# A change to a kernel

A Trainium2 kernel in raw Bass. Each change is traced through the code before it is run; then its result is given, and at the end why.

## The inputs

From the reference program:

~~~python
kernel_name = 'mk_flamingo_gated_d1_seqx_r8_0289f3'
~~~

The reference program's inputs, by name, type and shape:

~~~text
x: float32 [32, 64, 512]
ctx_4096: float32 [32, 64, 512]
fside_Bx32xSxS2_0: float32 [32, 32, 64, 64]
mask_BxSxS2_bk0: bool [32, 64, 64]
g_xattn: float32 [1]
g_ffn: float32 [1]
L0_xattn_Wq: float32 [512, 4096]
L0_xattn_Wk: float32 [512, 4096]
L0_xattn_Wv: float32 [512, 4096]
L0_xattn_Wo: float32 [4096, 512]
L0_ffn_weight: float32 [512, 512]
L0_ffn_bias: float32 [512]
L0_ffn_lora_A: float32 [3, 16, 512]
L0_ffn_lora_B: float32 [3, 512, 16]
L0_ffn_lora_start_indices: int32 [4]
~~~

## The kernel

This version passes the check below. Parts that the changes do not touch are left out, as marked.

~~~python
from contextlib import ExitStack
import numpy as np
import concourse.bass as bass
from concourse import mybir
F32 = mybir.dt.float32
F32R = mybir.dt.float32r
I32 = mybir.dt.int32
U8 = mybir.dt.uint8
ALU = mybir.AluOpType
ACT = mybir.ActivationFunctionType
X = mybir.AxisListType.X
P = 128
NB = 32
S = 64
D = 512
H = 32
DH = 128
NL = 3
R = 16
C = D // P
BLK = 512
BLOCKS = NB * S // BLK
PB = BLK // P
BATCHES = BLK // S
G = 4
GROUPS = BLOCKS * H // G
FIRST_GROUPS = H // G
SLOTS = BLOCKS * H
# ... lines 29 to 43 stand in the diff
def turn_at(n):
    b, s = divmod(n, H)
    if n < SLOTS and b > 0 and s in FFN_TURNS:
        return FFN, b - 1, FFN_TURNS.index(s)
    if n < SLOTS and b < BLOCKS - 1 and s in LEAD_TURNS:
# ... lines 49 to 65 left out
def piece_at(n):
# ... lines 67 to 71 left out
    if n < SLOTS and b < BLOCKS - 1 and s in LEAD_PIECES:
        return 8 * b + 4 + LEAD_PIECES.index(s), "context", LEAD_CHUNKS[LEAD_PIECES.index(s)]
    return None
PIECES = 28
# ... lines 76 to 94 stand in the diff
        if u == PAIRS - 1:
            slots[at + 3], slots[at + 4] = slots[at + 3][:2], slots[at + 3][2:]
        if n in slots:
            return u, slots[n]
# ... lines 99 to 104 stand in the diff
    if n in S_ROUNDS:
        return ROUNDS.index(n), "context", S_ROUNDS.index(n)
    return None
# ... lines 108 to 121 left out
def jobs_in(n):
    found = []
    if values_at(n):
        found += [("v", values_at(n)[0], t) for t in values_at(n)[1]]
    if output_at(n):
        found += [("o", output_at(n)[0], t) for t in output_at(n)[1]]
    if turn_at(n):
        found += [("turn", *turn_at(n))]
    if lora_at(n):
        found += [("lora", *lora_at(n))]
    if dense_at(n):
        found += [("dense", dense_at(n)[0], t) for t in dense_at(n)[1]]
    if products_at(n):
        u, products = products_at(n)
        found += [("w", u, p, t) for p, t in products]
    return found
FIRST_JOBS = [("turn", LEAD, 0, t) for t in range(PB)] + [("v", 0, t) for t in range(PB)]
END = BLOCKS - 1
LAST_JOBS = ([("dense", END - 1, t) for t in range(1, PB)] + [("o", GROUPS - 1, t) for t in range(PB)]
             + [("turn", FFN, END, 0), ("turn", FFN, END, 1), ("lora", END, 0), ("turn", FFN, END, 2),
                ("turn", FFN, END, 3), ("dense", END, 0), ("dense", END, 1), ("lora", END, 1), ("dense", END, 2),
# ... lines 143 to 149 stand in the diff
    PLACE["o", GROUPS - 1, _t] = PLACE["dense", END, _t] = ("q", "k", "s0", "s1")[_t]
    PLACE["turn", FFN, END, _t] = ("pv0", "pv1", PLACE["dense", END - 1, 2], PLACE["dense", END - 1, 3])[_t]
for _p in range(2):
    PLACE["lora", END, _p] = f"pv{_p}"
# ... lines 154 to 175 left out
def flamingo_block(nc, x, ctxt, pair_bias, mask, wq, wk, wv, wo, g_xattn, g_ffn, wf, fbias, lora_a, lora_b,
                   lora_starts, lora_const, out):
    with ExitStack() as ctx:
        def cols(i, n):
            return slice(i * n, (i + 1) * n)
        def sb(name, shape, dt=F32):
            return ctx.enter_context(nc.sbuf_tensor(name, shape, dt))
        def two(name, shape):
            return [sb(f"{name}_{p}", shape, F32R) for p in ("hi", "lo")]
        def pb(name):
            return ctx.enter_context(nc.psum_tensor(name, [P, 512], F32))
        def sem(name):
            return ctx.enter_context(nc.semaphore(name))
        xt = [two(f"xt{i}", [P, C, BLK]) for i in range(2)]
# ... lines 190 to 214 left out
        kept_gate = sb("kept_gate", [P, BLOCKS * PB])
        row_max = sb("row_max", [P, PB])
        row_sum = sb("row_sum", [P, PB])
        row_inv = sb("row_inv", [P, PB])
        row_scale = sb("row_scale", [P, PB])
# ... lines 220 to 231 stand in the diff
        minus_half = sb("minus_half", [P, PB])
        rstd = sb("rstd", [P, PB])
        ident = sb("ident", [P, P])
        g_in = sb("g_in", [P, 2])
# ... lines 236 to 242 stand in the diff
        vo_bank = [pb(f"vo_bank{i}") for i in range(2)]
        s_two = ctx.enter_context(nc.psum_tensor("s_two", [P, PB, 2, P], F32))
        pv_two = ctx.enter_context(nc.psum_tensor("pv_two", [P, PB, 2, P], F32))
# ... lines 246 to 250 left out
        raw_q_in, raw_k_in, mask_in, gate_in, g1_in, starts_in, const_in = (
            sem(f"{m}_in") for m in ("raw_q", "raw_k", "mask", "gate", "g1", "starts", "const"))
        raw_vo_in, stage_in, bias_in, lead_ct_in = (
            [sem(f"{m}_in{i}") for i in range(2)] for m in ("raw_vo", "stage", "bias", "lead_ct"))
        x_in, lead_wv_in, stored = ([sem(f"{m}{i}") for i in range(PB)] for m in ("x_in", "lead_wv_in", "stored"))
        q_ps, k_ps, s_ps, pv_ps, vo_ps = (sem(f"{m}_ps") for m in ("q", "k", "s", "pv", "vo"))
        q_hi, k_hi, turn_hi, v_hi, pt_hi, ot_hi, wq_hi, wk_hi, wv_hi, wo_hi, stage_hi, lead_ct_hi, lora_hi = (
            sem(f"{m}_hi") for m in ("q", "k", "turn", "v", "pt", "ot", "wq", "wk", "wv", "wo", "stage", "lead_ct", "lora"))
        q_lo, k_lo, v_lo, pt_lo, ot_lo, wq_lo, wk_lo, wv_lo, wo_lo, stage_lo, lead_ct_lo, lora_lo = (
            sem(f"{m}_lo") for m in ("q", "k", "v", "pt", "ot", "wq", "wk", "wv", "wo", "stage", "lead_ct", "lora"))
        wq_saved, wk_saved, wv_saved, wo_saved, wq_back, wk_back, wv_back, wo_back = (
            sem(f"w{m}_{w}") for w in ("saved", "back") for m in "qkvo")
        vo_free, v_free, ot_b, ot_sum, acc_done = sem("vo_free"), sem("v_free"), sem("ot_b"), sem("ot_sum"), sem("acc_done")
        gate_done, exp_done, var_done, pow_done, bias_done = (
            sem(f"{m}_done") for m in ("gate", "exp", "var", "pow", "bias"))
        score_b_done, score_done, max_done, shift_done, sum_done, inv_done, rscale_done, prob_done = (
            sem(f"{m}_done") for m in ("score_b", "score", "max", "shift", "sum", "inv", "rscale", "prob"))
        product_in, sums_in, weights_in = ([sem(f"{m}_in{i}") for i in range(2)] for m in ("product", "sums", "weights"))
        mix_done, mix_hi, mix_lo, mix_hi_saved, mix_lo_saved = (
# ... lines 270 to 277 stand in the diff
            return bank[:, :].rearrange("p (a b) -> p a b", a=n)
        def flat(t):
            return t.rearrange("p a b -> p (a b)")
        def f32(part):
            return part.bitcast(F32)
        def emptied(eng, job):
            if job is not None:
                who, count = EMPTIED[job]
                eng.wait_ge(v_free if who == "act" else vo_free, count)
        def wait(eng, done, count):
            if count > 0:
                eng.wait_ge(done, count)
        def bank_of(job):
            return banks[PLACE[job]]
# ... lines 292 to 297 left out
        def mm3(pe, to, left, right, first, last):
            pe.matmul(to, left[0], right[0], start=first, stop=False)
            pe.matmul(to, left[0], right[1], start=False, stop=False)
            return pe.matmul(to, left[1], right[0], start=False, stop=last)
# ... lines 302 to 306 left out
        def _(sp):
# ... lines 308 to 354 left out
            def raw_pair(n):
                i, g = n % G, n // G
                for k in range(2):
                    if i in (1, 2) and g + 1 < FIRST_GROUPS:
                        piece = 2 * (i - 1) + k
# ... lines 360 to 369 left out
            def bias(m):
                wait(sp, score_b_done, 2 * m - 2)
                load(raw_bias[m % 2][:, :, :, :].rearrange("p a b c -> p (a b c)"), pair_bias[m], bias_in[m % 2])
            def piece(z):
                if z >= PIECES:
                    return
                b, s = divmod(z, 8)
                to, done = stage[z % 2], stage_in[z % 2]
                wait(sp, stage_lo, z - 1 if z >= 4 else 0)
                if z == 2:
                    sp.wait_ge(zero_done, 1)
                    sp.dma_start(by(to, C)[:, :, 0:RANKS], lora_a).then_inc(done, 16)
# ... lines 382 to 389 stand in the diff
                    load(to[:, :], ctxt[C * (b + 1) + LEAD_CHUNKS[s - 4]], done)
            def mix_saved(r):
                sp.wait_ge(mix_hi_saved, 32 * (r + 1))
                sp.wait_ge(mix_lo_saved, 32 * (r + 1))
            def save_mixed(n, k):
                r, what, i = round_at(n)
                for part, src, split, saved in ((0, f32(mixed_hi[:, :]), mix_hi, mix_hi_saved),
                                                (1, mixed(what)[k][:, :], mix_lo, mix_lo_saved)):
                    sp.wait_ge(split, 2 * r + k + 1)
                    if what == "context":
                        sp.dma_start(ctxt_mixed[i // 2, k, i % 2, part], src).then_inc(saved, 16)
                    else:
                        sp.dma_start(wv_mixed[i // 4, k, :, i % 4 // 2, :, part, cols(i % 2, HALF)].rearrange("w p d -> p w d"),
                                     src.rearrange("p (w d) -> p w d", w=2)).then_inc(saved, 16)
            def load_weights(i):
                if i == 0:
                    sp.wait_ge(wo_lo, G * FIRST_GROUPS)
                else:
                    mix_saved(ROUNDS.index(T_ROUNDS[i - 1]))
                for k in range(2):
                    src = wv.rearrange("(g c) p d -> g c p d", c=C)[2 * (i // 4):2 * (i // 4) + 2, 2 * k + i % 4 // 2]
                    sp.dma_start(raw_vo[k][:, :].rearrange("p (g d) -> p g d", g=2),
                                 src[:, :, cols(i % 2, HALF)].rearrange("g p d -> p g d")).then_inc(weights_in[k], 16)
            def load_product(number):
                u, p = FIRST_PAIR + number // len(PRODUCTS), PRODUCTS[number % len(PRODUCTS)]
                if number < 2:
                    sp.wait_ge(vo_ps, NUMBER["v", 2 * FIRST_PAIR - 1, PB - 1] + 1)
                else:
                    v, q = FIRST_PAIR + (number - 2) // len(PRODUCTS), PRODUCTS[(number - 2) % len(PRODUCTS)]
                    sp.wait_ge(vo_ps, NUMBER["w", v, q, 1] + 1)
                if p in WEIGHT_SIDE:
                    l, c = WEIGHT_SIDE[p]
                    first = C * ((2 * u + l) % FIRST_GROUPS) + c
                    src = wv_split[first:first + 2].rearrange("c p d -> p c d")
                else:
                    mix_saved(ROUNDS.index(T_ROUNDS[4 * (u % 4) + 3]))
                    src = wv_mixed[u % 4, MIXED_SIDE[p][0], MIXED_SIDE[p][1]].rearrange("k p a d -> p k (a d)")
                sp.dma_start(f32(v_both[:, cols(number % 2, 2), :, :]).rearrange("p c a d -> p c (a d)"),
                             src).then_inc(product_in[number % 2], 16)
            def load_sums(u, p):
                if (u, p) == (FIRST_PAIR, 6):
                    sp.wait_ge(wq_lo, H)
                    sp.wait_ge(wk_lo, H)
                if p in (6, 7):
                    mix_saved(ROUNDS.index(S_ROUNDS[2 * (u // 4) - 3]))
                    if u > FIRST_PAIR:
                        sp.wait_ge(vo_ps, NUMBER["w", u - 1, 5 if p == 6 else 3, 1] + 1)
                else:
                    sp.wait_ge(vo_ps, NUMBER["w", u, 6 if p == 5 else 7, 1] + 1)
                at, (k, half) = int(p in (7, 3)), SUM_SIDE[p]
                sp.dma_start(f32(sums[:, at, :, :, :]).rearrange("p k a s -> p (k a) s"),
                             ctxt_mixed[u // 4 - 2, k, :, :, :, cols(half, HALF)].rearrange("k a p s -> p (k a) s")
                             ).then_inc(sums_in[at], 16)
            def product_loads(n):
# ... lines 444 to 447 left out
                if FIRST_PAIR <= u + 1 < PAIRS:
# ... lines 449 to 451 left out
                    if i == (5 if u + 1 == FIRST_PAIR else 6):
                        load_sums(u + 1, 6)
                        load_sums(u + 1, 7)
                    if i == 7:
# ... lines 456 to 466 stand in the diff
            def store(b, t):
                emptied(sp, ("dense", b, t))
                sp.dma_start(out[PB * b + t], acc[b % 2][:, t, :]).then_inc(stored[t], 16)
# ... lines 470 to 488 left out
            for n in range(SLOTS):
# ... lines 490 to 494 left out
                if n == 0:
                    sp.wait_ge(wv_lo, C)
                    for c in range(C):
# ... lines 498 to 505 stand in the diff
                if n > 0:
                    raw_pair(n + 1)
                product_loads(n)
                if n == LAST:
                    pair_back(SLOTS)
                at = piece_at(n)
# ... lines 512 to 518 left out
                        store(dense_at(n - 1)[0], t)
                if s == X_LOAD and b < BLOCKS - 1:
                    if b == 0:
                        sp.wait_ge(wv_lo, C)
                    for t in range(PB):
                        wait(sp, stored[t], 16 * b)
                        load(acc[(b + 1) % 2][:, t, :], x[PB * (b + 1) + t], x_in[t])
                if round_at(n - 1):
# ... lines 527 to 540 stand in the diff
                store(END, t)
            for t in range(PB):
                sp.wait_ge(stored[t], 16 * BLOCKS)
        @block.tensor
        def _(pe):
            def queries(n):
                b = n // H
                if n % H == 0:
                    emptied(pe, ("turn", LEAD, b, PB - 1))
                if n < H:
                    pe.wait_ge(wq_lo, n + 1)
# ... lines 552 to 557 stand in the diff
                mm.then_inc(q_ps, 1)
            def keys(n):
                b = n // H
# ... lines 561 to 564 left out
                wait(pe, k_lo, n)
                for c in range(C):
                    mm = mm3(pe, k_bank[:, :], parts(k_w, slice(None), c, slice(None)),
                             parts(ct[b % 2], slice(None), c, slice(None)), c == 0, c == C - 1)
                mm.then_inc(k_ps, 1)
            def first_keys(c):
# ... lines 571 to 576 left out
                mm = mm3(pe, k_bank[:, :], parts(k_w, slice(None), c, slice(None)),
# ... lines 578 to 580 left out
            def first_values(c):
                pe.wait_ge(wv_lo, c + 1)
                for t in range(PB):
                    mm = mm3(pe, bank_of(("v", 0, t))[:, :], parts(ct[0], slice(None), c, cols(t, P)),
# ... lines 585 to 587 left out
            def values(g, t):
                job, b = ("v", g, t), g // (H // G)
                if t == 0:
# ... lines 591 to 594 left out
                    if g % (H // G) == 0:
                        pe.wait_ge(stage_lo, 8 * b)
                emptied(pe, USED_LAST[job])
                for c in range(C):
# ... lines 599 to 605 stand in the diff
                    if u % 4 == 0 and p == 1:
                        pe.wait_ge(stage_lo, 8 * (u // 4))
# ... lines 608 to 613 stand in the diff
                    else:
                        c, half = CONTEXT_SIDE[p]
                        left = parts(ct[u // 4 % 2], slice(None), c + k, cols(2 * half + t, P))
                    mm = mm3(pe, bank_of(job)[:, :], left, parts(v_w, slice(None), 2 * (number % 2) + k, slice(None)),
                             k == 0, k == 1)
                mm.then_inc(vo_ps, 1)
            def products(n, k):
# ... lines 621 to 627 stand in the diff
                    pe.wait_ge(ot_lo, G * (g + 1))
                    if g < FIRST_GROUPS:
                        pe.wait_ge(wo_lo, G * (g + 1))
# ... lines 631 to 633 left out
                output_heads(g, t, range(G)).then_inc(vo_ps, 1)
            def output_heads(g, t, heads):
                for h in heads:
                    mm = mm3(pe, bank_of(("o", g, t))[:, :], parts(ot[(G * g + h) % OT_BUFS], slice(None), cols(t, P)),
# ... lines 638 to 646 left out
            def scores(n):
# ... lines 648 to 650 left out
                for m in range(PB):
                    mm = both(pe, s_two[:, m, :, :], parts(qt, slice(None), cols(m, P)), kt[:, m, :, :])
                mm.then_inc(s_ps, 1)
            def attention(n):
# ... lines 655 to 658 left out
                for t in range(PB):
                    mm = both(pe, pv_two[:, t, :, :], parts(v, slice(None), t, slice(None)), pt[:, t, :, :])
                mm.then_inc(pv_ps, 1)
            def turn(norm, b, t):
# ... lines 663 to 665 left out
                for c in range(C):
                    mm = pe.transpose(bank_of(job)[:, cols(c, P)], xn[t % 2][:, cols(c, P)], ident[:, :])
                mm.then_inc(vo_ps, 1)
            def lora_inner(b, p):
                job = ("lora", b, p)
                emptied(pe, USED_LAST[job])
                emptied(pe, ("turn", FFN, b, 2 * p + 1))
                if b == 0:
# ... lines 674 to 680 stand in the diff
                dense_rows(b, t)
                dense_lora(b, t)
            def dense_rows(b, t):
                job = ("dense", b, t)
                if t == 0:
                    pe.wait_ge(stage_lo, 8 * min(b + 1, BLOCKS - 1) + C)
                emptied(pe, USED_LAST[job])
                f_w = ct[0 if b == BLOCKS - 1 else b % 2]
                for c in range(C):
                    mm3(pe, bank_of(job)[:, :], parts(xt[b % 2], slice(None), c, cols(t, P)),
                        parts(f_w, slice(None), c, slice(None)), c == 0, False)
# ... lines 692 to 699 stand in the diff
                main_job(n, 0)
                main_job(n, 1)
                if turn_at(n):
                    turn(*turn_at(n))
# ... lines 704 to 763 left out
        def _(act):
            def hi(to, src, done, func=ACT.Copy):
                act.activation(to, src, func).then_inc(done, 1)
# ... lines 767 to 799 left out
            def values(g, t):
                job = ("v", g, t)
                wait(act, v_lo, G * (g - V_BLOCKS // 2 + 1))
                act.wait_ge(vo_ps, NUMBER[job] + 1)
                act.activation(values_f[:, v_block(g, t // 2), t % 2, :], bank_of(job)[:, :], ACT.Copy).then_inc(v_free, 1)
            def head_values(n):
                g, h = divmod(n, G)
                wait(act, pv_ps, n)
                if g < 2 * FIRST_PAIR:
                    emptied(act, ("v", g, PB - 1))
# ... lines 810 to 816 stand in the diff
            def main_job(n, k):
                if values_at(n):
                    g, tiles = values_at(n)
                    values(g, tiles[k])
            def products(n):
                u, found = products_at(n) or (None, ())
                g, half = (2 * u + 1, 1) if found else (0, 0)
                for p, t in found:
                    if p == 1:
                        act.wait_ge(v_lo, V_READ[g, half])
                        act.wait_ge(vo_ps, NUMBER["w", u, 1, t] + 1)
                        act.activation(values_f[:, v_block(g, half), t, :], bank_of(("w", u, 1, t))[:, :],
                                       ACT.Copy).then_inc(v_free, 1)
            def mixed_part(n, k):
                r, what, i = round_at(n)
                act.wait_ge(mix_done, 4 * (r + 1))
                wait(act, mix_hi_saved, 16 * (2 * r + k))
                wait(act, mix_lo, 2 * r + k)
                hi(mixed_hi[:, :], mixed(what)[k][:, :], mix_hi)
            def probabilities(n):
# ... lines 837 to 840 left out
                for r in range(2):
                    rows = cols(r, S)
# ... lines 843 to 848 left out
            def attention(n):
                if n >= OT_BUFS:
                    act.wait_ge(vo_ps, NUMBER["o", (n - OT_BUFS) // G, PB - 1] + 1)
# ... lines 852 to 856 left out
            def turn(norm, b, t):
                job = ("turn", norm, b, t)
                act.wait_ge(vo_ps, NUMBER[job] + 1)
                hi(xt[b % 2][0][:, :, cols(t, P)], by(bank_of(job), C), turn_hi)
# ... lines 861 to 870 stand in the diff
                    if b > 0 and c == LEAD_CHUNKS[0]:
                        act.wait_ge(vo_ps, NUMBER["dense", b - 1, PB - 1] + 1)
# ... lines 873 to 894 stand in the diff
                if round_at(n - 1):
                    mixed_part(n - 1, 0)
                if n > 0:
# ... lines 898 to 901 left out
                if lora_at(n):
                    lora(*lora_at(n))
                products(n)
                if n > 0:
                    attention_half(n - 1)
# ... lines 907 to 913 stand in the diff
            def first_context(c):
                if c < 2:
                    act.wait_ge(lead_ct_in[c], 16)
                    hi(ct[0][0][:, c, :], xn[c][:, :], lead_ct_hi)
                else:
                    act.wait_ge(stage_in[c - 2], 16)
# ... lines 920 to 958 left out
        def _(dve):
            def lo(to, src, of, done):
                dve.tensor_tensor(to, src, f32(of), ALU.subtract).then_inc(done, 1)
# ... lines 962 to 967 left out
            def weights_o(n, k):
                i, g = n % G, n // G
                if i == G - 1 and n < H:
                    dve.wait_ge(wo_hi, G * g + k + 1)
                    lo(o_w[1][:, k, :], raw_vo[k][:, :], o_w[0][:, k, :], wo_lo)
                elif i == 0 and 0 < n <= H:
                    dve.wait_ge(wo_hi, G * (g - 1) + 2 + k + 1)
                    lo(o_w[1][:, 2 + k, :], raw_vo[k][:, :], o_w[0][:, 2 + k, :], wo_lo)
            def output(g, t):
# ... lines 977 to 980 left out
                dve.tensor_tensor(acc[b % 2][:, t, :], bank_of(job)[:, :], acc[b % 2][:, t, :],
                                  ALU.add).then_inc(vo_free, 1)
# ... lines 983 to 986 left out
            def products(n, k):
                if not products_at(n):
                    return
                u, found = products_at(n)
                fourth, second, third, top = (2 * u + 1, 1), (2 * u + 1, 0), (2 * u, 1), (2 * u, 0)
# ... lines 992 to 998 stand in the diff
                        for of, to in steps:
                            if p in (2, 6, 4):
                                dve.wait_ge(v_lo, V_READ[to])
                            last = dve.tensor_tensor(values_f[:, v_block(*to), t, :], bank_of(("w", u, p, t))[:, :],
                                                     values_f[:, v_block(*of), t, :], ALU.add)
                        last.then_inc(vo_free, 1)
            def transposes(n):
# ... lines 1006 to 1008 left out
                dve.transpose(turned[:, :, :], score[:, :, :]).then_inc(square_done, 1)
                dve.wait_ge(square_done, n + 1)
                for a in range(2):
                    for i in range(2):
                        of, to = cols(2 * a + i, S // 2), cols(2 * a + 1 - i, S // 2)
                        last = dve.transpose(turned[to, :, cols(i, S // 2)], score[of, :, cols(1 - i, S // 2)])
                last.then_inc(turn_done, 1)
            def rest_of_probabilities(n):
                dve.wait_ge(pt_hi, n + 1)
                for r in range(2):
                    rows = cols(r, S)
                    last = dve.tensor_tensor(pt[rows, :, 1, rows], turned[rows, :, :], f32(pt[rows, :, 0, rows]),
                                             ALU.subtract)
                last.then_inc(pt_lo, 1)
            def scores(n):
# ... lines 1024 to 1027 left out
                for part, plus, done in ((1, raw_bias[m % 2][:, n % 2, :, :], score_b_done),
                                         (0, score[:, :, :], score_done)):
                    for a in range(2):
                        rows = cols(a, S)
                        last = dve.scalar_tensor_tensor(out=score[rows, :, :], in0=s_two[rows, :, part, rows],
# ... lines 1033 to 1056 left out
            def normalise(norm, b, t):
                r = run(norm, b)
                dve.wait_ge(rstd_done, 2 * r + t // 2 + 1)
                if t >= 2:
                    dve.wait_ge(vo_ps, NUMBER["turn", norm, b, t - 2] + 1)
                elif r > 0:
                    before = [job for job in ALL_JOBS if job[0] == "turn" and run(job[1], job[2]) == r - 1]
                    dve.wait_ge(vo_ps, NUMBER[before[t + 2]] + 1)
                    if r == 1:
                        dve.wait_ge(seg_done, 2 * NL + 3)
                dve.tensor_scalar(xn[t % 2][:, :], acc[b % 2][:, t, :], mean_var[:, t, 0:1], rstd[:, t:t + 1],
                                  ALU.subtract, ALU.mult).then_inc(xn_done, 1)
            def turn(norm, b, t):
                job, at = ("turn", norm, b, t), (slice(None), slice(None), cols(t, P))
# ... lines 1071 to 1088 stand in the diff
                dve.tensor_tensor(acc[b % 2][:, t, :], bank_of(job)[:, :], acc[b % 2][:, t, :],
                                  ALU.add).then_inc(vo_free, 1)
            def constants(part):
                if part == 0:
# ... lines 1093 to 1104 stand in the diff
                else:
                    j = part - 1
                    dve.wait_ge(seg_done, 2 * j)
                    dve.tensor_scalar(seg_j[:, :], lconst[:, 0:NB], starts_f[:, j:j + 1], None,
                                      ALU.is_ge).then_inc(seg_done, 1)
                    dve.wait_ge(seg_done, 2 * j + 1)
                    dve.tensor_tensor(seg[:, :], seg[:, :], seg_j[:, :], ALU.add).then_inc(seg_done, 1)
                    if j == NL:
                        dve.wait_ge(seg_done, 2 * NL + 2)
                        dve.tensor_scalar(use[:, :], seg[:, :], lconst[:, NB:NB + 1], None,
                                          ALU.is_equal).then_inc(seg_done, 1)
# ... lines 1116 to 1125 stand in the diff
                if turn_at(n):
                    normalise(*turn_at(n))
                if n > 0:
# ... lines 1129 to 1204 left out
        def _(pool):
            def lo(to, src, of, done):
                pool.tensor_tensor(to, src, f32(of), ALU.subtract).then_inc(done, 1)
# ... lines 1208 to 1220 left out
            def deviations(norm, b, pair):
                r, at = run(norm, b), (slice(None), cols(pair, 2))
# ... lines 1223 to 1232 left out
            def masks(b):
                pool.tensor_scalar(mask_add[:, :, :], mask_u8[:, cols(b, PB), :], -1.0, -MASKED, ALU.add,
                                   ALU.mult).then_inc(mask_done, 1)
                pool.wait_ge(mask_done, b + 1)
            def add_bias(n):
                m = n // 2
                at = raw_bias[m % 2][:, n % 2, :, :]
                pool.wait_ge(bias_in[m % 2], 16 * (m // 2 + 1))
                pool.tensor_tensor(at, at, mask_add[:, :, :], ALU.add).then_inc(bias_done, 1)
            def piece(n):
                z, what, c = piece_at(n)
                b = n // H
# ... lines 1245 to 1251 stand in the diff
                    to = ct[(b - 1) % 2] if what == "dense" else ct[(b + 1) % 2]
                    lo(to[1][:, c, :], stage[z % 2][:, :], to[0][:, c, :], stage_lo)
            def head_values(n):
                g, h = divmod(n, G)
                pool.wait_ge(v_hi, n + 1)
                for half in range(2):
                    last = pool.tensor_tensor(v[1][:, cols(half, 2), :], values_f[:, v_block(g, half), :, cols(h, DH)],
                                              f32(v[0][:, cols(half, 2), :]), ALU.subtract)
                last.then_inc(v_lo, 1)
            def mix(n):
                r, what, i = round_at(n)
# ... lines 1263 to 1276 left out
            def mixed_rest(n, k):
                r, what, i = round_at(n)
                t = mixed(what)[k]
                pool.wait_ge(mix_hi, 2 * r + k + 1)
                lo(t[:, :], t[:, :], mixed_hi[:, :], mix_lo)
# ... lines 1282 to 1297 left out
            def slot(n):
# ... lines 1299 to 1305 left out
                    if n > 0:
                        weights_k(n + 1)
                if n != 1:
# ... lines 1309 to 1314 stand in the diff
                    deviations(*sums_at(n))
                shift(n)
                if n == 0:
                    weights_k(1)
                else:
                    if n == 1:
# ... lines 1321 to 1327 stand in the diff
            pool.memset(ident[:, :], 0.0).then_inc(ident_done, 1)
            pool.wait_ge(ident_done, 1)
            pool.affine_select(out=ident[:, :], in_=ident[:, :], compare_op=ALU.not_equal, fill=1.0, base=0,
                               pattern=[[-1, P]], channel_multiplier=1).then_inc(ident_done, 1)
# ... lines 1332 to 1350 left out
def kernel(**inputs):
# ... lines 1352 to 1359 left out
    mask = a["mask_BxSxS2_bk0"].reshape(BLOCKS, PB, 2, S, S)
    arrays = {
# ... lines 1362 to 1371 left out
        "wf": a["L0_ffn_weight"].T.reshape(C, P, D),
        "fbias": a["L0_ffn_bias"].reshape(1, D),
        "lora_a": a["L0_ffn_lora_A"].reshape(NL * R, C, P).transpose(2, 1, 0),
# ... lines 1375 to 1381 stand in the diff
    args = [nc.dram_tensor(k, v.shape, _mybir.dt.from_np(v.dtype), kind="ExternalInput").ap()
            for k, v in arrays.items()]
    args.append(nc.dram_tensor("out_0", (BLOCKS * PB, P, D), _mybir.dt.float32, kind="ExternalOutput").ap())
# ... lines 1385 to 1387 left out
~~~

## The check

Each version is built for the chip and then run in the instruction-level simulator with its race detector on. The run must end, and the outputs must be finite and agree with the reference within bounds. A version can fail by a data race, a semaphore race, a deadlock, NaN or inf, wrong values, a read of memory that it has not written, or a refusal by the build. The simulator fills memory that was never written with NaN and refuses most reads of bytes that still belong to an earlier tile. The race detector takes semaphore waits and drains, with what follows from them, as order. Queue order serves between TensorE's matmuls and transposes, except in the row-tile case below; on another engine it does not order a compute instruction's write after an earlier compute instruction's read, whatever the distance. It also counts as data races, when nothing orders them, two engines on one PSUM bank and 32-partition quadrant, reads included; two matmuls from different row tiles of one tiling mode into one bank and quadrant; and two Pool instructions in which different Q7 cores both read or both write the same 16 partitions, the cores being counted from each operand's start partition. A wait on an engine's compute instruction covers its earlier compute instructions. Most reads of SBUF or PSUM bytes last written under another tensor's name are refused, padding included.

## Change 1, to the kernel above

~~~diff
--- before.py
+++ after.py
@@ -29,15 +29,14 @@
 LAST = SLOTS - 1
 OT_BUFS = 5
 RANKS = NL * R
-STACK = 2 * RANKS
-BIAS_ROW = STACK
+BIAS_ROW = RANKS
 PAIR = 2 * P
 SCALE = float(DH) ** -0.5
 EPS = 1e-5
 MASKED = -1e30
 LEAD, FFN = 0, 1
 FFN_SUMS, FFN_PIECES, FFN_TURNS, LORA, DENSE = (5, 6), (7, 8, 11, 12), (9, 10, 13, 14), (14, 17), (17, 18)
-X_LOAD, LEAD_SUMS, LEAD_PIECES, LEAD_TURNS = 20, (22, 25), (20, 21, 24, 25), (25, 26, 29, 30)
+X_LOAD, LEAD_SUMS, LEAD_PIECES, LEAD_TURNS = 20, (22, 25), (19, 20, 24, 25), (25, 26, 29, 30)
 LEAD_CHUNKS = (0, 2, 1, 3)
 CONSTANTS, LORA_LOAD, LORA_PIECES = (6, 7, 8, 9, 10), 11, (13, 14)
 WARM_UP = 10
@@ -76,19 +75,20 @@
 PAIRS = GROUPS // 2
 FIRST_PAIR = 8
 HALF = BLK // 2
-PRODUCTS = (1, 2, 6, 7, 4, 5, 3)
+PRODUCTS = (1, 2, 6, 7, 4, 3, 5)
 CONTEXT_SIDE = {1: (0, 0), 2: (2, 0), 4: (2, 1)}
 SUM_SIDE = {6: (0, 0), 7: (0, 1), 5: (1, 1), 3: (1, 0)}
 WEIGHT_SIDE = {1: (0, 0), 2: (0, 2), 3: (1, 2)}
 MIXED_SIDE = {6: (1, 1), 7: (0, 1), 4: (1, 0), 5: (0, 0)}
-T_ROUNDS = [*range(33, 52, 2), 61, 65, 69, 72, 77, 80]
+T_ROUNDS = [*range(33, 50, 2), 55, *range(60, 76, 3)]
 S_ROUNDS = [H * b + s for b in (1, 2) for s in LEAD_PIECES[1::2]]
 ROUNDS = sorted(T_ROUNDS + S_ROUNDS)
+NEXT_SLOT = 50
 def products_at(n):
     for u in range(FIRST_PAIR, PAIRS):
         at = 2 * G * u
         slots = {at - 4: ((1, 0), (1, 1), (2, 0), (2, 1)), at - 1: ((6, 0), (6, 1), (7, 0)),
-                 at: ((7, 1), (4, 0), (4, 1)), at + 3: ((5, 0), (5, 1), (3, 0), (3, 1))}
+                 at: ((7, 1), (4, 0), (4, 1)), at + 3: ((3, 0), (3, 1), (5, 0), (5, 1))}
         if u == FIRST_PAIR:
             slots[at - 3], slots[at - 2] = slots[at - 4][:2], slots[at - 4][2:]
             del slots[at - 4]
@@ -99,6 +99,13 @@
     return None
 def product_number(u, p):
     return len(PRODUCTS) * (u - FIRST_PAIR) + PRODUCTS.index(p)
+def in_query_bank(u, p, t):
+    return (p, t) == (6, 1) or (p, t) == (3, 1) and u < PAIRS - 1
+def in_next(n):
+    for m, late in ((n - 1, False), (n - 2, True)):
+        if round_at(m) and late == (m >= NEXT_SLOT):
+            return m
+    return None
 def round_at(n):
     if n in T_ROUNDS:
         return ROUNDS.index(n), "weights", T_ROUNDS.index(n)
@@ -143,7 +150,9 @@
                 ("dense", END, 3)])
 ALL_JOBS = FIRST_JOBS + [j for n in range(SLOTS) for j in jobs_in(n)] + LAST_JOBS
 NUMBER = {j: i for i, j in enumerate(ALL_JOBS)}
-PLACE = {j: f"vo{i % 2}" for i, j in enumerate(ALL_JOBS)}
+IN_QUERY_BANK = [j for j in ALL_JOBS if j[0] == "w" and in_query_bank(*j[1:])]
+PLACE = {j: f"vo{i % 2}" for i, j in enumerate([j for j in ALL_JOBS if j not in IN_QUERY_BANK])}
+PLACE.update({j: "q" for j in IN_QUERY_BANK})
 for _t in range(PB):
     PLACE["turn", LEAD, 0, _t] = ("s0", "s1", "q", "s0")[_t]
     PLACE["v", 0, _t] = ("vo0", "vo1", "pv0", "pv1")[_t]
@@ -220,12 +229,13 @@
         mask_u8 = sb("mask_u8", [P, BLOCKS * PB, S], U8)
         mask_add = sb("mask_add", [P, PB, S])
         row_kept = sb("row_kept", [P, BLOCKS * PB])
-        a_both, b_w = sb("a_both", [P, C, STACK], F32R), two("b", [P, D])
-        lora_u = sb("lora_u", [P, PAIR])
+        a_both, b_w = sb("a_both", [P, C, P], F32R), two("b", [P, D])
+        lora_u, lora_of_lo = sb("lora_u", [S, PAIR]), sb("lora_of_lo", [S, PAIR])
         stage = [sb(f"stage{i}", [P, 512]) for i in range(2)]
         mixed_hi = sb("mixed_hi", [P, 512], F32R)
         xn = [sb(f"xn{i}", [P, D]) for i in range(2)]
-        lo_t = two("lora", [P, 2, PAIR])
+        lora_both = sb("lora_both", [P, 2, PAIR], F32R)
+        bias_gate = sb("bias_gate", [P, 1])
         stats = sb("stats", [P, PB, 6])
         mean_var = sb("mean_var", [P, PB, 2])
         var_eps = sb("var_eps", [P, PB])
@@ -236,7 +246,7 @@
         gate = sb("gate", [P, 2])
         starts_i = sb("starts_i", [P, 4], I32)
         starts_f = xn[0][:, 2 * NB:2 * NB + 4]
-        lconst = sb("lconst", [P, NB + 1])
+        lconst = sb("lconst", [P, NB + 2])
         seg, seg_j = (xn[0][:, cols(k, NB)] for k in range(2))
         use = sb("use", [P, NB])
         q_bank, k_bank = pb("q_bank"), pb("k_bank")
@@ -270,8 +280,8 @@
             sem(f"mix_{m}") for m in ("done", "hi", "lo", "hi_saved", "lo_saved"))
         stats_done, aggr_done, rstd_done, xn_done = (
             sem(f"{m}_done") for m in ("stats", "aggr", "rstd", "xn"))
-        ident_done, zero_done, seg_done, mask_done, kept_done, half_done, row_done, pt_zero, square_done, turn_done, table_done = (
-            sem(f"{m}_done") for m in ("ident", "zero", "seg", "mask", "kept", "half", "row", "pt_zero", "square", "turn", "table"))
+        ident_done, zero_done, seg_done, mask_done, kept_done, half_done, row_done, ranks_done, pt_zero, square_done, turn_done, table_done = (
+            sem(f"{m}_done") for m in ("ident", "zero", "seg", "mask", "kept", "half", "row", "ranks", "pt_zero", "square", "turn", "table"))
         def parts(pair, *at):
             return [p[at] for p in pair]
         def by(bank, n):
@@ -382,8 +392,8 @@
                 elif z == 3:
                     sp.wait_ge(zero_done, 2)
                     for k in range(2):
-                        sp.dma_start(to[cols(k, RANKS), :], lora_b).then_inc(done, 16)
-                    sp.dma_start(to[BIAS_ROW:BIAS_ROW + 1, :], fbias).then_inc(done, 16)
+                        sp.dma_start(to[S * k:S * k + RANKS, :], lora_b).then_inc(done, 16)
+                        sp.dma_start(to[S * k + BIAS_ROW:S * k + BIAS_ROW + 1, :], fbias).then_inc(done, 16)
                 elif s < 4:
                     load(to[:, :], wf[s], done)
                 else:
@@ -456,11 +466,11 @@
                         load_product(product_number(u + 1, 4))
                 if FIRST_PAIR <= u < PAIRS:
                     if i == 1:
+                        load_product(product_number(u, 3))
                         load_product(product_number(u, 5))
-                        load_product(product_number(u, 3))
                     if i == 2:
+                        load_sums(u, 3)
                         load_sums(u, 5)
-                        load_sums(u, 3)
                     if i == 3 and u + 1 < PAIRS:
                         load_product(product_number(u + 1, 1))
                         load_product(product_number(u + 1, 2))
@@ -498,8 +508,10 @@
                         load(wv_split[c], f32(flat(v_both[:, c, :, :])), wv_saved)
                 if H <= n + 1 < SLOTS:
                     head_back(n + 1)
-                if round_at(n - 2):
+                if round_at(n - 2) and n - 2 < NEXT_SLOT:
                     save_mixed(n - 2, 1)
+                if round_at(n - 3) and n - 3 >= NEXT_SLOT:
+                    save_mixed(n - 3, 1)
                 pair_back(n)
                 if n % 2 == 0 and 2 <= n < SLOTS - 2:
                     bias(n // 2 + 1)
@@ -527,14 +539,15 @@
                     save_mixed(n - 1, 0)
                 if n == H:
                     load_weights(0)
-                if round_at(n - 2):
-                    r, what, i = round_at(n - 2)
-                    if what == "weights" and i + 1 < len(T_ROUNDS):
-                        load_weights(i + 1)
-                    elif what == "context":
-                        mix_saved(r)
-                        piece(8 * (i // 2 + 1) + 6 + 2 * (i % 2))
-                        piece(8 * (i // 2 + 1) + 7 + 2 * (i % 2))
+                for m in (n - 2, n - 3):
+                    if round_at(m) and (m == n - 3) == (m >= NEXT_SLOT):
+                        r, what, i = round_at(m)
+                        if what == "weights" and i + 1 < len(T_ROUNDS):
+                            load_weights(i + 1)
+                        elif what == "context":
+                            mix_saved(r)
+                            piece(8 * (i // 2 + 1) + 6 + 2 * (i % 2))
+                            piece(8 * (i // 2 + 1) + 7 + 2 * (i % 2))
             for t in range(PB):
                 store(END - 1, t)
             for t in range(PB):
@@ -552,6 +565,10 @@
                 else:
                     pe.wait_ge(wq_back, 16 * (n - H + 1))
                 wait(pe, q_lo, n)
+                if 0 < n < SLOTS:
+                    for job in jobs_in(n - 1):
+                        if job in IN_QUERY_BANK:
+                            emptied(pe, job)
                 for c in range(C):
                     mm = mm3(pe, q_bank[:, :], parts(q_w, slice(None), c, slice(None)),
                              parts(xt[b % 2], slice(None), c, slice(None)), c == 0, c == C - 1)
@@ -599,7 +616,7 @@
                     mm = mm3(pe, bank_of(job)[:, :], parts(ct[b % 2], slice(None), c, cols(t, P)),
                              parts(v_w, slice(None), c, slice(None)), c == 0, c == C - 1)
                 mm.then_inc(vo_ps, 1)
-            def product(u, p, t):
+            def product(n, u, p, t):
                 job, number = ("w", u, p, t), product_number(u, p)
                 if t == 0:
                     pe.wait_ge(product_in[number % 2], 16 * (number // 2 + 1))
@@ -608,6 +625,8 @@
                     if p in SUM_SIDE:
                         pe.wait_ge(sums_in[int(p in (7, 3))], 16 * (2 * (u - FIRST_PAIR) + 1 + int(p in (5, 3))))
                 emptied(pe, USED_LAST[job])
+                if job in IN_QUERY_BANK:
+                    pe.wait_ge(q_lo, n + 1)
                 for k in range(2):
                     if p in SUM_SIDE:
                         left = [sums[:, int(p in (7, 3)), k, part, cols(t, P)] for part in range(2)]
@@ -621,7 +640,7 @@
                 if products_at(n):
                     u, found = products_at(n)
                     for p, t in found[2 * k:2 * k + 2]:
-                        product(u, p, t)
+                        product(n, u, p, t)
             def output(g, t):
                 job = ("o", g, t)
                 if t == 0:
@@ -674,7 +693,7 @@
                     pe.wait_ge(stage_lo, 4)
                 for c in range(C):
                     for part in range(2):
-                        mm = pe.matmul(bank_of(job)[0:STACK, 0:PAIR], a_both[:, c, :], xt[b % 2][part][:, c, cols(p, PAIR)],
+                        mm = pe.matmul(bank_of(job)[:, 0:PAIR], a_both[:, c, :], xt[b % 2][part][:, c, cols(p, PAIR)],
                                        start=c + part == 0, stop=c + part == C)
                 mm.then_inc(vo_ps, 1)
             def dense(b, t):
@@ -692,8 +711,10 @@
             def dense_lora(b, t):
                 job = ("dense", b, t)
                 pe.wait_ge(lora_lo, 2 * b + t // 2 + 1)
-                mm3(pe, bank_of(job)[:, :], parts(lo_t, slice(None), t // 2, cols(t % 2, P)),
-                    parts(b_w, slice(None), slice(None)), False, True).then_inc(vo_ps, 1)
+                for part in range(2):
+                    mm = pe.matmul(bank_of(job)[:, :], lora_both[:, t // 2, cols(t % 2, P)], b_w[part][:, :],
+                                   start=False, stop=part == 1)
+                mm.then_inc(vo_ps, 1)
             def slot(n):
                 queries(n)
                 keys(n)
@@ -810,7 +831,7 @@
                 elif g % 2 == 0:
                     emptied(act, ("w", g // 2, 4, 1))
                 else:
-                    emptied(act, ("w", g // 2, 3, 1))
+                    emptied(act, ("w", g // 2, 5, 1))
                 for half in range(2):
                     last = act.activation(v[0][:, cols(half, 2), :], values_f[:, v_block(g, half), :, cols(h, DH)], ACT.Copy)
                 last.then_inc(v_hi, 1)
@@ -861,10 +882,10 @@
             def piece(n):
                 z, what, c = piece_at(n)
                 b = n // H
-                act.wait_ge(stage_in[z % 2], 16 * (z // 2 + 1 + (z % 2 * 2 if z >= 3 else 0)))
+                act.wait_ge(stage_in[z % 2], 16 * (z // 2 + 1 + (z % 2 * 3 if z >= 3 else 0)))
                 if what == "lora":
-                    to = a_both[:, :, 0:RANKS] if c == 0 else b_w[0][:, :]
-                    hi(to, by(stage[0], C)[:, :, 0:RANKS] if c == 0 else stage[1][:, :], stage_hi)
+                    to = a_both[:, :, 0:S] if c == 0 else b_w[0][:, :]
+                    hi(to, by(stage[0], C)[:, :, 0:S] if c == 0 else stage[1][:, :], stage_hi)
                 elif what == "dense":
                     hi(ct[(b - 1) % 2][0][:, c, :], stage[z % 2][:, :], stage_hi)
                 else:
@@ -873,22 +894,25 @@
                     hi(ct[(b + 1) % 2][0][:, c, :], stage[z % 2][:, :], stage_hi)
             def lora(b, p):
                 emptied(act, ("lora", b, p))
-                hi(lo_t[0][:, p, :], lora_u[:, :], lora_hi)
+                act.wait_ge(ranks_done, 3 * (2 * b + p + 1))
+                hi(lora_both[0:S, p, :], lora_u[:, :], lora_hi)
             def slot(n):
                 if n > 0:
                     head_values(n - 1)
                     queries(n)
                 if n + 1 < H:
                     weights_q(n + 1)
-                if n not in (1, 2):
+                if n not in (1, 2, 3):
                     weights_vo(n)
                 if n > 0:
                     keys(n)
                 if n + 1 < H:
                     weights_k(n + 1)
+                if in_next(n) == n - 2:
+                    mixed_part(n - 2, 1)
                 if n > 0:
                     probabilities(n - 1)
-                if n in (1, 2):
+                if n in (1, 2, 3):
                     weights_vo(n)
                 if piece_at(n):
                     piece(n)
@@ -907,7 +931,7 @@
                 exps(n)
                 if n > 0:
                     attention(n - 1)
-                if round_at(n - 1):
+                if in_next(n) == n - 1:
                     mixed_part(n - 1, 1)
             def load(to, src, done):
                 act.dma_start(to, src).then_inc(done, 16)
@@ -992,7 +1016,7 @@
                 for p, t in found[2 * k:2 * k + 2]:
                     steps, after = {1: ((), None), 2: (((fourth, top),), 1), 6: (((fourth, second),), 1),
                                     7: (((second, fourth),), 6), 4: (((fourth, third),), 7),
-                                    5: (((fourth, fourth), (second, second)), 4), 3: (((second, second),), 5)}[p]
+                                    3: (((second, second),), 6), 5: (((second, second), (fourth, fourth)), 3)}[p]
                     if steps:
                         dve.wait_ge(vo_ps, NUMBER["w", u, p, t] + 1)
                         emptied(dve, ("w", u, after, t))
@@ -1071,18 +1095,24 @@
                 dve.wait_ge(turn_hi, TURNED[job])
                 lo(xt[b % 2][1][at], by(bank_of(job), C), xt[b % 2][0][at], vo_free)
             def lora_gate(b, p):
-                job, rows = ("lora", b, p), slice(0, STACK)
+                job, z = ("lora", b, p), 2 * b + p
                 dve.wait_ge(vo_ps, NUMBER[job] + 1)
                 dve.wait_ge(seg_done, 2 * NL + 3)
-                dve.wait_ge(row_done, 2)
-                wait(dve, lora_lo, 2 * b + p)
-                batches = use[rows, cols(2 * b + p, PAIR // S)]
-                dve.tensor_tensor(lora_u[rows, :].rearrange("p (b s) -> p b s", s=S),
-                                  bank_of(job)[rows, 0:PAIR].rearrange("p (b s) -> p b s", s=S),
-                                  batches.unsqueeze(2).to_broadcast([STACK, PAIR // S, S]), ALU.mult).then_inc(vo_free, 1)
+                dve.wait_ge(row_done, 1)
+                wait(dve, lora_lo, z)
+                for to, half, done in ((lora_u, 0, ranks_done), (lora_of_lo, 1, vo_free)):
+                    rows = cols(half, S)
+                    batches = use[rows, cols(z, PAIR // S)]
+                    dve.tensor_tensor(to[:, :].rearrange("p (b s) -> p b s", s=S),
+                                      bank_of(job)[rows, 0:PAIR].rearrange("p (b s) -> p b s", s=S),
+                                      batches.unsqueeze(2).to_broadcast([S, PAIR // S, S]), ALU.mult).then_inc(done, 1)
+                emptied(dve, job)
+                dve.wait_ge(ranks_done, 3 * z + 1)
+                dve.scalar_tensor_tensor(out=lora_u[:, :], in0=lora_u[:, :], scalar=bias_gate[0:S, 0:1],
+                                         in1=lora_of_lo[:, :], op0=ALU.add, op1=ALU.add).then_inc(ranks_done, 2)
             def lora_rest(b, p):
                 dve.wait_ge(lora_hi, 2 * b + p + 1)
-                lo(lo_t[1][:, p, :], lora_u[:, :], lo_t[0][:, p, :], lora_lo)
+                lo(lora_both[S:P, p, :], lora_u[:, :], lora_both[0:S, p, :], lora_lo)
             def dense(b, t):
                 job = ("dense", b, t)
                 dve.wait_ge(vo_ps, NUMBER[job] + 1)
@@ -1093,12 +1123,9 @@
                     dve.memset(stage[0][:, :], 0.0).then_inc(zero_done, 1)
                     dve.memset(stage[1][:, :], 0.0).then_inc(zero_done, 1)
                 elif part == 1:
-                    dve.memset(lora_u[:, :], 0.0).then_inc(row_done, 1)
-                    dve.wait_ge(row_done, 1)
-                    dve.tensor_scalar(lora_u[BIAS_ROW:BIAS_ROW + 1, :], lora_u[BIAS_ROW:BIAS_ROW + 1, :],
-                                      gate[BIAS_ROW:BIAS_ROW + 1, 1:2], None, ALU.add).then_inc(row_done, 1)
                     dve.wait_ge(starts_in, 16)
                     dve.wait_ge(const_in, 16)
+                    dve.tensor_tensor(bias_gate[:, :], gate[:, 1:2], lconst[:, NB + 1:NB + 2], ALU.mult).then_inc(row_done, 1)
                     dve.tensor_copy(starts_f[:, :], starts_i[:, :]).then_inc(seg_done, 1)
                     dve.wait_ge(seg_done, 1)
                     dve.tensor_scalar(seg[:, :], lconst[:, 0:NB], starts_f[:, 0:1], None, ALU.is_ge).then_inc(seg_done, 1)
@@ -1116,10 +1143,13 @@
             def slot(n):
                 if n > 0:
                     queries(n)
-                    weights_o(n, 0)
+                    if n >= G:
+                        weights_o(n, 0)
                     transposes(n - 1)
                     keys(n)
                     rest_of_probabilities(n - 1)
+                    if n < G:
+                        weights_o(n, 0)
                     weights_o(n, 1)
                 if sums_at(n):
                     statistics(*sums_at(n))
@@ -1245,7 +1275,7 @@
                 pool.wait_ge(stage_hi, z + 1)
                 if what == "lora":
                     if c == 0:
-                        lo(a_both[:, :, RANKS:STACK], by(stage[0], C)[:, :, 0:RANKS], a_both[:, :, 0:RANKS], stage_lo)
+                        lo(a_both[:, :, S:P], by(stage[0], C)[:, :, 0:S], a_both[:, :, 0:S], stage_lo)
                     else:
                         lo(b_w[1][:, :], stage[1][:, :], b_w[0][:, :], stage_lo)
                 else:
@@ -1309,6 +1339,8 @@
                     weights_v(n)
                 if piece_at(n):
                     piece(n)
+                if in_next(n) == n - 2:
+                    mixed_rest(n - 2, 1)
                 if round_at(n - 1):
                     mixed_rest(n - 1, 0)
                 if sums_at(n):
@@ -1321,7 +1353,7 @@
                         weights_v(n)
                     attention(n - 1)
                 probabilities(n)
-                if round_at(n - 1):
+                if in_next(n) == n - 1:
                     mixed_rest(n - 1, 1)
                 if round_at(n):
                     mix(n)
@@ -1375,7 +1407,8 @@
         "lora_b": a["L0_ffn_lora_B"].transpose(0, 2, 1).reshape(NL * R, D),
         "lora_starts": a["L0_ffn_lora_start_indices"].reshape(1, NL + 1),
         "lora_const": _np.concatenate([_np.tile(_np.arange(NB, dtype=_np.float32), (P, 1)),
-                                       (_np.arange(P)[:, None] % RANKS // R + 2).astype(_np.float32)], axis=1),
+                                       (_np.arange(P)[:, None] % S // R + 2).astype(_np.float32),
+                                       (_np.arange(P)[:, None] == BIAS_ROW).astype(_np.float32)], axis=1),
     }
     arrays = {f"in_{k}": _np.ascontiguousarray(v) for k, v in arrays.items()}
     nc = _bacc.Bacc("TRN2", target_bir_lowering=False, num_devices=1, dynamic_dma_scratch_size=1024)
~~~

### Trace

1. Hunks in order.
- Constants: `STACK` goes, `BIAS_ROW` is 48, `LEAD_PIECES` is (19,20,24,25).
- Product order swaps 3 and 5. `T_ROUNDS` is respaced. `NEXT_SLOT` is 50. `in_query_bank` and `in_next` are new.
- `PLACE` puts some products in `q`; the vo parity is recounted.
- Buffers: `a_both` [P,C,P], `lora_of_lo`, `lora_both`, `bias_gate`, `lconst` NB+2. Semaphore `ranks_done` is new.
- SP: lora_b loads at rows 0 and 64 with two bias rows; product and sum loads swapped; late save at n-3.
- PE: queries wait for borrowed banks, product waits `q_lo`, lora matmul is 128 rows, dense_lora is two matmuls.
- ACT: head_values wait, stage count, lora, weights_vo at slot 3, late mixed part.
- DVE: product steps, lora_gate, lora_rest, constants, weights_o position.
- Pool: a_both low half, mixed_rest timing. Host: two constant columns.

2. Stage count. For z=3 the loads are two lora_b and two fbias, 64, after 16 for z=1. ACT waits 16*(1+1+3)=80. For z=5: 16*(2+1+3)=96 = 80+16. For z=2 the factor is 0, and 32 is right.

3. Are the padding rows written? Both stages are zeroed (`zero_done` 1 and 2 awaited by SP). Stage 0 columns 48..63 of each chunk are zero, so `a_both[:, :, 0:S]` and `S:P` are fully written. Stage 1 rows 49..63 and 113..127 stay zero, so `b_w` is whole. `lora_u` is written over all 64 rows, `lora_both` over 0:64 by ACT and 64:128 by DVE. No unwritten byte remains.

4. Lora arithmetic. The bank gives rows 0..63 = A_hi x and 64..127 = A_lo x, both masked, then added. Row 48 is zero from A, so `bias_gate`, nonzero only where p equals 48, puts the gate there. The stationary operand has u_hi above u_lo, and `b_w[part]` repeats B in both halves, so two matmuls give (u_hi+u_lo)(B_hi+B_lo). The index column is `p % 64 // 16 + 2`: unchanged values for ranks 0..47, repeated at 64. Rows 48..63 multiply zero.

5. Legality of lora_gate. For half 1 the inputs are PSUM rows 64.. and `use` rows 64.., with output at 0; one PSUM input only. The later op has `lora_u`, `bias_gate`, `lora_of_lo` all starting at partition 0. `lora_rest` has both SBUF inputs at 0 and output at 64. The two-quadrant hang of the Trainium skill's page "VectorE: DVE Perf Modes" needs two SBUF inputs in different quadrants; none here.

6. Semaphores there. Per z: +1, then +2, total 3(z+1), which ACT awaits. For z=0: wait 1, then 3; z=7: wait 22, then 24. All increments come from DVE in order. `emptied(dve, job)` covers the second multiply. Is the +2 legal? The Trainium skill's overview page says compute semaphores increment by 1, yet names no check that refuses 2, and `then_inc` takes a count. A residual risk of refusal remains.

7. Reuse of `lora_u` and `lora_of_lo`: `wait(dve, lora_lo, z)` follows the previous `lora_rest`, which waited for `lora_hi`, and which was queued after the sum. A wait on it covers the earlier ones. The rewrite of `lora_both` by the next block follows a lora job on PE that stands after the previous block's dense jobs.

8. `bias_gate` reads `gate` after no printed gate wait; the removed line also read `gate` there, and whatever ordered it is not printed. `lconst` has `const_in` above it. Its DMA line is left out; the array and tile both have 34 columns. `row_done` reaches 1 and lora_gate waits 1.

9. Product steps. Product 6 sets second; 7 reads second and sets fourth; 4 reads fourth. Now 3 adds into second: is its write after 7's read ordered? Product 4 already waited `emptied` of 7 on DVE, for the same t. Product 5 writes fourth, read by 4: it waits for 3, queued after 4, so 4 is covered. Sums are the same. ACT waits for 5 at the odd group, the last writer.

10. Product loads. Numbers 5 and 6 of a pair are now 3 and 5. Load of 3 waits for product 7, load of 5 for 4, both at slot `at`; the next pair's 1 and 2 wait for 3 and 5 at slot at+3, where SP also issues them. `sums[1]` serves 7 then 3, `sums[0]` serves 6 then 5; the waits name exactly those.

11. Query bank. At slot n the product waits `q_lo` n+1, so ACT and DVE have finished reading queries(n). queries(n+1) waits `emptied` for each borrowed job of slot n. Pair 8: (6,1) at slot 63, queries(64) waits. Middle: pair 10, (3,1) at 83, queries(84) waits. Last: pair 15 has only (6,1), at 119. Could it lock? DVE runs `queries(n)` first in its slot, and scores(n) on PE need that `q_lo` too; ACT queries(n) needs head_values(n-1), fed by PE slot n-1. No cycle shows in the printed lines; the place of products inside the PE slot is left out.

12. vo parity. Fifteen jobs leave the alternation; places and `USED_LAST` follow `PLACE` as far as printed. The `USED_LAST` computation itself is left out.

13. Rounds. `T_ROUNDS` has 9+1+6 = 16 entries; S rounds are 52, 57, 84, 89. Round 49 is early: part 1 in slot 50, save and load_weights(9) at SP 51, before 55. Round 52: part 1 at 54, save at 55, pieces 14 and 15 at 55, used at 56 and 57. Round 55: part 1 at 57, SP saves at 58 ahead of round 57's part 0. Rounds 60 and 63: weights for 63 load at SP 63, mix ends Pool slot 63. Round 75 is saved at 78, before pair 11 needs it; 89 at 92, before load_sums for pair 12 at 94.

14. Part 1 on ACT in slot n waits for the save of part 0 at SP n-1, whose data come from slots n-1. That is looser than the early form, which waits in slot n itself. Pool keeps the order 2r+1 before the next round.

15. Piece at slot 19. ACT waits for dense(b-1,3), on PE by slot 18; DENSE is (17,18) and PE slot 18 needs nothing of ACT slot 19. Round at slot 20 follows the piece of slot 20 on Pool.

16. Slots 1 to 3. ACT's weights_vo(3) now follows probabilities(2), which needs DVE transposes(2). DVE's `weights_o(3,0)`, which waits `wo_hi` 1, moves behind transposes and rest_of_probabilities under `if n < G`, so that circle is broken. Nothing ACT does in slot 3 before weights_vo(3) is printed as needing a later Pool instruction.

17. Space: `a_both` +512, `lora_of_lo` +1024, `lora_both` against two lo_t tiles -2048, small additions. The total falls.

18. Weighing. No fault was followed to a failure. The riskiest new access is the product in `q_bank`, closed by `pe.wait_ge(q_lo, n + 1)` and by `emptied(pe, job)` in queries. What is left is the +2 increment and unseen lines. The forecast is a pass.

Verdict before the run: it passes the check (chance of passing: 71 in 100).

### Result

The version failed with a semaphore race.

~~~text
SemaphoreRace: SP (I-1046) waits for semaphore $193 mix_lo_saved >= 352, which can be met by SP (I-1031) (incremented it to 352) and also by SP (I-1043) (incremented it to 368): on hardware the wait may pass after either.
~~~

## Trying a fix

SP's wait for `mix_lo_saved` >= 352 can be met at 352 or at 368. `mix_saved(r)` asks 32 * (r + 1), so r is 10, and `ROUNDS[10]` is 55. In SP slot 58, `save_mixed(55, 1)` raises the count to 352, `save_mixed(57, 0)` to 368, and only then does `load_weights(10)` call `mix_saved(10)`. Nothing puts the last save after the fourth count of round 55. The new spacing 55, 57 with `NEXT_SLOT` makes n - 3 and n - 1 both rounds. A repair must put the wait before the next save. Moving the part 0 save behind the `for m in (n - 2, n - 3)` block does so and keeps the schedule. No other printed slot pairs a finished round with a new one.

~~~diff
--- before.py
+++ after.py
@@ -536,6 +536,4 @@
                         wait(sp, stored[t], 16 * b)
                         load(acc[(b + 1) % 2][:, t, :], x[PB * (b + 1) + t], x_in[t])
-                if round_at(n - 1):
-                    save_mixed(n - 1, 0)
                 if n == H:
                     load_weights(0)
@@ -549,4 +547,6 @@
                             piece(8 * (i // 2 + 1) + 6 + 2 * (i % 2))
                             piece(8 * (i // 2 + 1) + 7 + 2 * (i % 2))
+                if round_at(n - 1):
+                    save_mixed(n - 1, 0)
             for t in range(PB):
                 store(END - 1, t)
~~~

In slot 58 SP now waits for all saves of round 55 before it issues the save that reaches 368, so that increment follows the wait. The wait needs only saves issued already, and no count or space changes. In every other slot the moved save meets no finished round. Left are the increment by 2 on `ranks_done`, the borrowed query bank and unprinted waits, any of which the first message may have hidden. Chance of passing: 80 in 100.

The patched version passed the check.

The pass confirms that no other fault of the check lay behind the race; the patched version was not run on a chip. The patch cures the fault, since the later save is now issued after the wait. It gives up an overlap: in slot 58 round 57's first save stands behind round 55's completed saves and `load_weights(10)`. Separate save semaphores for weights and context rounds, with their counts redone, would be another place to mend (not run), so a repair need not put the wait before the next save, as the try says it must.

## Why change 1 failed

A wait is safe from an increment ordered after it or after those it counted. Before the change, no two rounds stood one slot apart, so saves of n-2 and n-1 never met. `mix_hi_saved` is guarded by ACT's wait in `mixed_part`. On a chip, by the Trainium skill's page "DMA: Bandwidth & Descriptors", a later DMA's early completions can fill the count.

The trace in hindsight. Step 13 held the decisive fact and stopped: "Round 55: part 1 at 57, SP saves at 58 ahead of round 57's part 0." It did not place `load_weights(10)` in the same slot, although `for m in (n - 2, n - 3)` stands after `save_mixed(n - 1, 0)`. Listing slot 58's SP instructions with their counts would have shown the race.

Step 14 examined the ACT wait for part 0's save but never asked whether `mix_lo_saved` has a guard like that of `mix_hi_saved`. Step 18 therefore named the wrong riskiest access, and it was false that only the +2 increment and unseen lines were left: the race stands in printed lines. The +2 increment left as a risk in step 6 stands unchanged in the patched version and is not refused.

To carry over. When a change moves a wait or an issue on a semaphore shared by successive DMAs, list each slot's issues with their cumulative counts, and check that no later DMA on that semaphore is issued before the wait unless something already orders it after the completions that the wait counts.
